# A change to a kernel

A Trainium2 kernel in raw Bass for eight cores. Each change is traced through the code before it is run; then its result is given, and at the end why.

## The inputs

From the reference program:

~~~python
kernel_name = 'mk_conv_seq_d1_conv_nchw192_8aa788'
_drawn_inputs = setup_inputs
def setup_inputs(seed: int = 0):
    np.random.seed(seed)
    _w = jnp.asarray
    def _rec_inputs():
        import jax
        import jax.numpy as jnp
        _gk = jax.random.key(seed)
        x = -0.0001538 + 1 * jax.random.normal(jax.random.fold_in(_gk, 1), (8, 192, 64, 64), jnp.float32)
        return x
    x = _rec_inputs()
    def _L0_conv_setup():
        import jax, jax.numpy as jnp
        import numpy as np
        LATENT = 96
        RDK = LATENT ** 0.5
        key = jax.random.key(seed)
        k1, k2, k3, k4, k5 = jax.random.split(key, 5)
        B, C, H, W = (8, 192, 64, 64)
        x = jax.random.normal(k1, (B, C, H, W), dtype=jnp.float32)
        Wt = jax.random.normal(k2, (3 * LATENT, C), dtype=jnp.float32) * 0.05
        bt = jax.random.normal(k3, (3 * LATENT,), dtype=jnp.float32) * 0.05
        Wd = jax.random.normal(k4, (C, LATENT), dtype=jnp.float32) * 0.05
        bd = jax.random.normal(k5, (C,), dtype=jnp.float32) * 0.05
        return {'x': x, 'Wt': Wt, 'bt': bt, 'Wd': Wd, 'bd': bd}
    _L0_conv_all = _L0_conv_setup()
    _L0_conv_in = {k: v for k, v in _L0_conv_all.items() if k in ('Wt', 'bt', 'Wd', 'bd', )}
    del _L0_conv_all
    return {
        "x": x,
        "L0_conv_Wt": _L0_conv_in["Wt"],
        "L0_conv_bt": _L0_conv_in["bt"],
        "L0_conv_Wd": _L0_conv_in["Wd"],
        "L0_conv_bd": _L0_conv_in["bd"],
    }
def setup_inputs(seed=0):
    import zlib
    import numpy as np
    out = dict(_drawn_inputs(seed))
    spreads = {}
    factors = {'L0_conv_Wt': 4.226}
    for name, (base, spread) in spreads.items():
        noise = np.random.default_rng([zlib.crc32(name.encode()), seed]).standard_normal(out[name].shape)
        drawn = base * np.exp(spread * noise) if base else spread * noise
        out[name] = jnp.asarray(drawn.astype(out[name].dtype))
    for name, factor in factors.items():
        out[name] = (out[name] * factor).astype(out[name].dtype)
    return out
~~~

## The kernel

This version passes the check below. Parts that the changes do not touch are left out, as marked.

~~~python
from contextlib import ExitStack
import numpy as np
import concourse.bass as bass
import concourse.mybir as mybir
from concourse.bass_utils import run_bass_kernel_spmd
F32 = mybir.dt.float32
F32R = mybir.dt.float32r
F16 = mybir.dt.float16
I32 = mybir.dt.int32
ALU = mybir.AluOpType
ACT = mybir.ActivationFunctionType
AX = mybir.AxisListType
P = 128
CHUNK = 512
def attention_conv_kernel(nc, x, x_parts, w_parts, wd, identity, out):
    C, N = x.shape
    L = wd.shape[0] - 1
    W3 = 3 * L
    R = C - P
    BIAS_LO = R + 32
    RB = BIAS_LO + 1
    HALVES = 2
    CH = C // HALVES
    CHUNKS = N // CHUNK
    QT = N // P
    KT = CHUNK // P
    MAXES = KT * CHUNKS
    V2 = 2 * L + 1
    ACC_STRIDE = CHUNK // 2
    HALF = CHUNK // 2
    END_ORDER = (1, 0)
    SCALE = float(L) ** -0.5
    P_SCALE_LOG = 10
    P_SHIFT = P_SCALE_LOG * float(np.log(2.0))
    C_LOG = int(np.ceil(np.log2(C)))
    QK_TOP_LOG = 11
    V_TOP_LOG = 14
    ROW_LOG = 15
    LS = L + 2
    LEAST = 2.0 ** -40
    EXPONENT_BITS = 0x7F800000
    KINDS = "qvk"
    WARM = 12
    WARM_BETWEEN = 6
    S_RING = 3
    FOUR = 4
    LO_AHEAD = 2
    M_RING = 2
    P_RING = 6
    LAG = 2
    IN_SECOND = (0, P - L - 2)
    IN_FIRST = (IN_SECOND[1], IN_SECOND[1] + P - L)
    THIRD = (IN_FIRST[1], L)
    THIRD_ROWS = THIRD[1] - THIRD[0]
    FIRST_QBS = (0, 2, 4, CHUNKS)
    FIRST = len(FIRST_QBS) - 1
    PASSES = [(0, KT * a, KT * b) for a, b in zip(FIRST_QBS, FIRST_QBS[1:])] + [(c, 0, QT) for c in range(1, CHUNKS)]
    LAST_PASS = len(PASSES) - 1
    BASE = [sum(end - first for _, first, end in PASSES[:p]) for p in range(len(PASSES) + 1)]
    TILES = BASE[-1]
    MAX_BASE = [b for b in BASE]
    PASS_OF = [p for p, (_, first, end) in enumerate(PASSES) for _ in range(first, end)]
    QK = [(name[0], int(name[1:])) for name in "k0 q0 q1 q2 q3 q4 q5 q6 q7 k1 k2 k5 k6 k7 k3 k4".split()]
    FROM_PSUM = 3
    RAW = [(name[0], int(name[1:])) for name in "v0 v1 q2 v2 q3 v3 q4 v4 q5 v5 k1 k2 q6 v6 q7 v7 k3 k4".split()]
    RAW_BANK = "m0 m1 a0 m0 a1 m1 a0 m0 a1 m1 a0 a1 a0 a1 a0 a1 a0 a1".split()
    TILES_MADE = [(name[0], int(name[1:])) for name in "k0 q0 q1 k5 k6 k7".split()]
    TILE_BANK = {"k0": "s0", "q0": "s1", "q1": "s2"}
    BY_BANK = [[u for u, name in enumerate(RAW_BANK) if name == of] for of in ("m0", "m1", "a0", "a1")]
    RAW_HEIR = {u: users[n - 1] for users in BY_BANK for n, u in enumerate(users) if n}
    Y_USES = [(name[0], int(name[1:])) for name in "v0 v1 v2 v3 v4 v5 v6 v7 f0 k5 k6 k7".split()]
    Y_AT = {(0, 2): ("v", 2), (0, 6): ("v", 3), (1, 1): ("v", 4), (1, 5): ("v", 5), (2, 1): ("v", 6), (2, 5): ("v", 7),
            (2, 9): ("k", 5), (2, 11): ("k", 6), (2, 13): ("k", 7)}
    FACTOR_AT = (2, 7)
    WD_AT = (3, 13)
    RAW_HI_AT = {(0, 0): ("q", 5), (0, 2): ("q", 6), (0, 4): ("q", 7), (0, 6): ("k", 1), (2, 7): ("k", 2),
                 (3, 9): ("k", 3), (3, 17): ("k", 4)}
    RAW_COPY_AT = {(0, 7): ("q", 4), (1, 2): ("q", 5), (1, 4): ("q", 6), (1, 6): ("q", 7), (2, 3): ("k", 1),
                   (2, 8): ("k", 2), (3, 10): ("k", 3), (3, 18): ("k", 4)}
    FIRST_RATES = (3, 5, 6, 6)
    EARLY_MAXES = 4
    AHEAD = 2
    MAX_AT = [{} for _ in PASSES]
    early = [(p, n) for p in range(1, FIRST) for n in range(BASE[p + 1] - BASE[p])] + [(FIRST, n) for n in range(MAXES)]
    early = early[EARLY_MAXES:]
    early_pairs = [(p, r) for p in range(FIRST) for r in range(0, BASE[p + 1] - BASE[p], 2)][:-AHEAD]
    for pair, rate in enumerate(FIRST_RATES):
        MAX_AT[0][2 * pair] = early[:rate]
        early = early[rate:]
    early_pairs = early_pairs[BASE[1] // 2:]
    for i, (p, r) in enumerate(early_pairs):
        MAX_AT[p][r] = early[i * len(early) // len(early_pairs):(i + 1) * len(early) // len(early_pairs)]
    end = BASE[FIRST] - BASE[FIRST - 1]
    for i in range(AHEAD):
        MAX_AT[FIRST - 1][end - 2 * AHEAD + 2 * i] = [(FIRST + 1, 2 * i), (FIRST + 1, 2 * i + 1)]
    FOURS = QT // FOUR
    def maxima_of_four(p, b):
        of, n = (p + 1, FOUR * (b + 1)) if b < FOURS - 1 else (p + 2, 0)
        return [(of, n + i) for i in range(FOUR)] if of <= LAST_PASS else []
    TURN_FOUR = 3
    PROJECT_FOURS = (4, 5)
    M_USES = [("max", n) for n in range(MAX_BASE[FIRST + 1] + FOUR)]
    for p in range(FIRST, LAST_PASS + 1):
        for b in range(FOURS):
            maxima = [("max", MAX_BASE[of] + n) for of, n in maxima_of_four(p, b)]
            M_USES += maxima[:-1]
            if b == TURN_FOUR and p < LAST_PASS:
                M_USES.append(("turn", p - FIRST))
            if b in PROJECT_FOURS and p < LAST_PASS:
                M_USES.append(("project", HALVES * (p - FIRST) + PROJECT_FOURS.index(b)))
            M_USES += maxima[-1:]
    M_USE_AT = {use: u for u, use in enumerate(M_USES)}
    def maxima_at(p, r):
        due = MAX_AT[p].get(r - r % 2, ())
        half = (len(due) + 3) // 2
        return due[r % 2:r % 2 + 1], due[2:half] if r % 2 == 0 else due[max(half, 2):]
    POOL_LO = list(range(BASE[1]))
    POOL_LO += [g for g in range(BASE[FIRST], TILES - 1) if (g - BASE[FIRST]) % FOUR == FOUR - 1]
    y_view = out.rearrange("(h c) n -> c h n", h=HALVES)
    x_view = x.rearrange("(h c) n -> c h n", h=HALVES)
    ctx = ExitStack()
    with ctx:
        def sb(name, shape, dt=F32):
            return ctx.enter_context(nc.sbuf_tensor(name, shape, dt))
        def bank(name):
            return ctx.enter_context(nc.psum_tensor(name, [P, CHUNK], F32))
        def sem(name):
            return ctx.enter_context(nc.semaphore(name))
        x_stage = sb("x_stage", [P, CHUNKS, 2, CHUNK])
        x_hi = sb("x_hi", [P, CHUNKS, 2, CHUNK], F32R)
        x_lo = sb("x_lo", [P, CHUNKS, 2, CHUNK], F32R)
        w_in = sb("w_in", [P, 3, W3])
        wd_in = sb("wd_in", [L + 1, C])
        wa_hi = sb("wa_hi", [P, W3], F32R)
        wa_lo = sb("wa_lo", [P, W3], F32R)
        wb_mix = sb("wb_mix", [P, W3], F32R)
        wb_bias = sb("wb_bias", [RB, W3], F32R)
        wd_hi = sb("wd_hi", [L + 1, C], F32R)
        wd_lo = sb("wd_lo", [L + 1, C], F32R)
        ident = sb("ident", [P, P])
        ones = sb("ones", [P, P])
        row_const = sb("row_const", [2, CHUNK], F16)
        x_part_max = sb("x_part_max", [P, CHUNKS])
        warm = sb("warm", [P, 1])
        stats = sb("stats", [P, P])
        stat_max = sb("stat_max", [P, 1])
        stat_diag = sb("stat_diag", [P, 3])
        stat_all = sb("stat_all", [P, 3])
        bound = sb("bound", [P, 1])
        inverse_bound = sb("inverse_bound", [P, 1])
        to_half = sb("to_half", [P, 1])
        v_to_half = sb("v_to_half", [P, 1])
        v_power = sb("v_power", [P, 1])
        s_scale = sb("s_scale", [P, 1])
        q_hi = sb("q_hi", [P, N], F16)
        q_lo = sb("q_lo", [P, N], F16)
        k_hi = sb("k_hi", [P, N + (FIRST - 1) * CHUNK], F16)
        k_lo = sb("k_lo", [P, N], F16)
        v_all = sb("v_all", [P, N])
        v_ops = sb("v_ops", [P, QT, V2 + 1], F16)
        v_copied = sb("v_copied", [P, KT, L])
        copied = sb("copied", [L, 3, CHUNK])
        part_max = sb("part_max", [P, KT, CHUNKS])
        neg_max = sb("neg_max", [P, KT])
        max_rows = sb("max_rows", [P, 2, KT], F16)
        minus_row = sb("minus_row", [LS, 1], F16)
        first_factor = sb("first_factor", [P, (FIRST - 1) * KT])
        acc_first = sb("acc_first", [P, FIRST - 1, KT, V2])
        p_hi = sb("p_hi", [P, P_RING, CHUNK], F16)
        p_lo = sb("p_lo", [P, P_RING, CHUNK], F16)
        acc_sb = sb("acc_sb", [P, KT, V2])
        inverse = sb("inverse", [P, KT])
        att = sb("att", [P, KT, L + 1])
        att_hi = sb("att_hi", [L + 1, CHUNK], F32R)
        att_lo = sb("att_lo", [L + 1, CHUNK], F32R)
        y_sb = x_stage[0:CH, CHUNKS - 2, :, :]
        q_third, k_third = (v_all[0:P // 2 + THIRD_ROWS, :].bitcast(F16)[:, half * N:(half + 1) * N] for half in range(2))
        p_full = x_stage[:, CHUNKS - 1, :, :]
        wa_in, wb_in, bias_in = (w_in[:, i, :] for i in range(3))
        s_bank = [bank(f"s_bank{i}") for i in range(S_RING)]
        acc_bank = [bank(f"acc_bank{i}") for i in range(2)]
        y_bank = bank("y_bank")
        m_bank = [bank(f"m_bank{i}") for i in range(M_RING)]
        by_name = {"s0": s_bank[0], "s1": s_bank[1], "s2": s_bank[2], "a0": acc_bank[0], "a1": acc_bank[1],
                   "m0": m_bank[0], "m1": m_bank[1]}
        later_s_bank = [s_bank[(BASE[FIRST] - S_RING + i) % S_RING] for i in range(S_RING)] + [y_bank]
        end_s_bank = m_bank
        end_turn_bank = [y_bank, m_bank[0]]
        end_y_bank = [s_bank[0:2], [s_bank[2], m_bank[1]]]
        wa_landed = sem("wa_landed")
        wb_landed = sem("wb_landed")
        bias_landed = sem("bias_landed")
        wd_landed = sem("wd_landed")
        ident_in = sem("ident_in")
        bias_rows = sem("bias_rows")
        x_ones_set = sem("x_ones_set")
        columns_set = sem("columns_set")
        w_hi_done = sem("w_hi_done")
        w_lo_done = sem("w_lo_done")
        x_in = [[sem(f"x_in{part}_{j}") for j in range(CHUNKS)] for part in range(2)]
        x_hi_done = sem("x_hi_done")
        xa_lo_done = sem("xa_lo_done")
        xb_lo_done = sem("xb_lo_done")
        x_max_done = sem("x_max_done")
        row_const_set = sem("row_const_set")
        q_rows_in = sem("q_rows_in")
        stat_done = sem("stat_done")
        stat_turned = sem("stat_turned")
        stat_spread = sem("stat_spread")
        scale_step = sem("scale_step")
        tile_made = sem("tile_made")
        raw_made = sem("raw_made")
        raw_out = sem("raw_out")
        tile_hi_done = sem("tile_hi_done")
        tile_lo_done = sem("tile_lo_done")
        tile_copied = sem("tile_copied")
        copy_lo_done = sem("copy_lo_done")
        v_turned = sem("v_turned")
        v_hi_done = sem("v_hi_done")
        v_copy_done = sem("v_copy_done")
        v_lo_done = sem("v_lo_done")
        wd_scaled = sem("wd_scaled")
        wd_hi_done = sem("wd_hi_done")
        wd_done = sem("wd_done")
        max_made = sem("max_made")
        max_taken = sem("max_taken")
        max_joined = sem("max_joined")
        max_rows_done = sem("max_rows_done")
        max_row_in = sem("max_row_in")
        keys_again = sem("keys_again")
        q_packed = sem("q_packed")
        k_packed = [sem(f"k_packed{c}") for c in range(CHUNKS)]
        factor_made = sem("factor_made")
        factor_done = sem("factor_done")
        first_joined = sem("first_joined")
        first_added = sem("first_added")
        s_made = sem("s_made")
        p_done = sem("p_done")
        p_lo_done = sem("p_lo_done")
        pool_lo_done = sem("pool_lo_done")
        pv_done = sem("pv_done")
        acc_out = [sem("acc_out0"), sem("acc_out1")]
        inverse_done = sem("inverse_done")
        acc_joined = sem("acc_joined")
        att_done = sem("att_done")
        att_turned = sem("att_turned")
        att_hi_done = sem("att_hi_done")
        att_lo_done = sem("att_lo_done")
# ... lines 249 to 265 left out
        HALVES_KNOWN = 7
        V_HALVES_KNOWN = 8
        S_SCALE_KNOWN = 9
        V_POWER_KNOWN = 10
        def half_cols(a):
            return slice(a * HALF, (a + 1) * HALF)
        def end_sums(s, c0, c1):
            return acc_bank[s // 2][:, (s % 2) * ACC_STRIDE + c0:(s % 2) * ACC_STRIDE + c1]
        def cols(j):
            return slice(j * CHUNK, (j + 1) * CHUNK)
        def pass_cols(p):
            return cols(p)
        def max_cols(p):
            return cols(0 if p < FIRST else p)
        def raw(kind, i):
            if kind == "v":
                return v_all[0:L, cols(i)]
            return x_stage[0:L, i - 2, 0, :] if kind == "q" else x_stage[0:L, i - 1, 1, :]
        def tile_bank(kind, i):
            name = f"{kind}{i}"
            if (kind, i) in RAW:
                return by_name[RAW_BANK[RAW.index((kind, i))]]
            return by_name[TILE_BANK[name]] if name in TILE_BANK else y_bank
        def wait_qk(eng, kind, i):
            u = QK.index((kind, i))
            if u < FROM_PSUM:
                eng.wait_ge(tile_lo_done, u + 1)
            else:
                eng.wait_ge(copy_lo_done, u - FROM_PSUM + 1)
        def s_of(g):
            if g >= BASE[LAST_PASS] and (g - BASE[LAST_PASS]) % (2 * FOUR) == 2 * FOUR - 1:
                return m_bank[1]
            return s_bank[g % S_RING] if g < BASE[FIRST] else later_s_bank[(g - BASE[FIRST]) % FOUR]
        def m_of(*use):
            return m_bank[M_USE_AT[use] % M_RING] if use in M_USE_AT else m_bank[0]
        def wait_m_free(eng, *use):
            if use not in M_USE_AT:
                eng.wait_ge(max_taken, MAXES * CHUNKS)
                eng.wait_ge(y_done, use[1] if use[0] == "project" else HALVES * use[1])
                return
            u = M_USE_AT[use]
            kind, n = M_USES[u - M_RING] if u >= M_RING else (None, 0)
# ... lines 308 to 313 left out
        def wait_later_s_free(eng, g):
            at = g - BASE[FIRST]
            of_last = g - BASE[LAST_PASS]
            if of_last == 2 * FOUR - 1:
                eng.wait_ge(max_taken, MAXES * CHUNKS)
                eng.wait_ge(y_done, HALVES * (CHUNKS - 2))
            elif of_last >= 2 * FOUR and of_last % FOUR == FOUR - 1:
                wait_s_free(eng, g - 2 * FOUR)
            elif at == FOUR - 1:
                eng.wait_ge(tile_copied, QK.index(("k", 7)) - FROM_PSUM + 1)
            else:
                wait_s_free(eng, g - (FOUR if at >= FOUR else S_RING))
        def wait_s_free(eng, g):
            if g in POOL_LO:
                eng.wait_ge(p_done, g + 1)
            else:
                eng.wait_ge(p_lo_done, g + 1 - sum(h <= g for h in POOL_LO))
        def wait_p_lo(eng, g):
            if g in POOL_LO:
                eng.wait_ge(pool_lo_done, POOL_LO.index(g) + 1)
            else:
                eng.wait_ge(p_lo_done, g + 1 - sum(h <= g for h in POOL_LO))
        def wait_y_free(eng, kind, i):
            at = Y_USES.index((kind, i))
            if at == 0:
                eng.wait_ge(scale_step, 3)
            elif Y_USES[at - 1][0] == "v":
                eng.wait_ge(v_copy_done, Y_USES[at - 1][1] + 1)
            elif Y_USES[at - 1][0] == "f":
                eng.wait_ge(factor_done, 1)
            else:
                eng.wait_ge(tile_copied, QK.index(Y_USES[at - 1]) - FROM_PSUM + 1)
        block = ctx.enter_context(nc.Block())
        @block.sync
        def _(sp):
            def load_x(j):
                for part in range(2):
                    sp.dma_start(x_stage[:, j, part, :], x_parts[:, part, cols(j)]).then_inc(x_in[part][j], 16)
            def move_max_rows(p):
                sp.wait_ge(max_rows_done, 2 * p + 2)
                for r in range(2):
                    rows = k_hi[L + r:L + r + 1, pass_cols(p)] if p < FIRST else k_lo[L + r:L + r + 1, cols(p - FIRST + 1)]
                    row = rows.rearrange("o (p t) -> o p t", t=KT)
                    sp.dma_start(row, max_rows[:, r, :]).then_inc(max_row_in, 16)
            def pack(hi, lo, third, hi_cols, at, landed):
                sp.dma_start(hi[L:P, hi_cols] if hi is k_hi else lo[L:P, at],
                             hi[IN_FIRST[0]:IN_FIRST[1], hi_cols]).then_inc(landed, 16)
                sp.dma_start(lo[LS:P, at] if hi is k_hi else hi[LS:P, at],
                             hi[IN_SECOND[0]:IN_SECOND[1], hi_cols]).then_inc(landed, 16)
                for half in range(2):
                    sp.dma_start(third[half * P // 2:half * P // 2 + THIRD_ROWS, at],
                                 hi[THIRD[0]:THIRD[1], hi_cols]).then_inc(landed, 16)
            def pack_q(half):
                sp.wait_ge(tile_hi_done, QK.index(("q", (half + 1) * CHUNKS // 2 - 1)) + 1)
                sp.wait_ge(v_turned, CHUNKS // 2)
                at = slice(half * N // 2, (half + 1) * N // 2)
                pack(q_hi, q_lo, q_third, at, at, q_packed)
            def pack_k(c):
                sp.wait_ge(tile_hi_done, QK.index(("k", c)) + 1)
                sp.wait_ge(v_turned, CHUNKS)
                pack(k_hi, k_lo, k_third, pass_cols(c + FIRST - 1), cols(c), k_packed[c])
            def load_x_res(c):
                if c >= 1:
                    sp.wait_ge(y_out, 16 * HALVES * c)
                else:
                    sp.wait_ge(xa_lo_done, CHUNKS - 1)
                    sp.wait_ge(xb_lo_done, CHUNKS - 1)
                    sp.wait_ge(x_max_done, CHUNKS - 1)
                sp.dma_start(y_sb[:, :, :], x_view[:, :, cols(c)]).then_inc(x_res_in, 16)
            def store_y(c):
                for h in range(HALVES):
                    sp.wait_ge(y_done, HALVES * c + h + 1)
                    sp.dma_start(y_view[:, h, cols(c)], y_sb[:, h, :]).then_inc(y_out, 16)
            sp.dma_start(w_in[:, 0, :], w_parts[:, 0, :]).then_inc(wa_landed, 16)
            for j in range(CHUNKS):
                load_x(j)
                if j == 2:
                    sp.dma_start(ident[:, :], identity).then_inc(ident_in, 16)
                if j == 4:
                    sp.wait_ge(row_const_set, 1)
                    rows = q_hi[L:LS, :].rearrange("r (j n) -> r j n", n=CHUNK)
                    sp.dma_start(rows, row_const[:, :].unsqueeze(1).broadcast_to([2, CHUNKS, CHUNK]))\
                        .then_inc(q_rows_in, 16)
            sp.dma_start(wd_in[:, :], wd).then_inc(wd_landed, 16)
            sp.wait_ge(tile_hi_done, 1)
            for p in range(1, FIRST):
                sp.dma_start(k_hi[0:L, pass_cols(p)], k_hi[0:L, pass_cols(0)]).then_inc(keys_again, 16)
            move_max_rows(0)
            load_x_res(0)
            for p in range(1, FIRST):
                move_max_rows(p)
                pack_q(p - 1)
            pack_k(1)
            for c in range(CHUNKS):
                if c + 1 < CHUNKS:
                    move_max_rows(c + FIRST)
                if c + 2 < CHUNKS:
                    pack_k(c + 2)
                if c >= 1:
                    store_y(c - 1)
                    load_x_res(c)
            for n, a in enumerate(END_ORDER):
                for h in range(HALVES):
                    sp.wait_ge(end_done, HALVES * n + h + 1)
                    at = slice((CHUNKS - 1) * CHUNK + a * HALF, (CHUNKS - 1) * CHUNK + (a + 1) * HALF)
                    sp.dma_start(y_view[:, h, at], y_sb[:, h, half_cols(a)]).then_inc(y_out, 16)
            sp.wait_ge(y_out, 16 * HALVES * (CHUNKS + 1))
        @block.gpsimd
        def _(pool):
            nc.gpsimd.memset(ones[:, :], 1.0).then_inc(columns_set, 1)
            nc.gpsimd.memset(stats[:, :], 0.0).then_inc(columns_set, 1)
            nc.gpsimd.memset(row_const[:, :], 2.0 ** ROW_LOG).then_inc(row_const_set, 1)
            pool.wait_ge(columns_set, 2)
            nc.gpsimd.memset(stats[:, 2:3], LEAST).then_inc(columns_set, 1)
            pool.wait_ge(columns_set, 3)
            nc.gpsimd.memset(x_lo[R:RB, :, 1, :].bitcast(F32), 1.0).then_inc(x_ones_set, 1)
            pool.wait_ge(x_ones_set, 1)
            nc.gpsimd.memset(v_ops[:, :, L:L + 1], 1.0).then_inc(columns_set, 1)
            pool.wait_ge(columns_set, 4)
            nc.gpsimd.memset(minus_row[L:LS, :], -2.0 ** ROW_LOG).then_inc(columns_set, 1)
            pool.wait_ge(columns_set, 5)
            for j in range(CHUNKS):
                pool.wait_ge(x_hi_done, 2 * j + 1)
                if j >= 1:
                    pool.wait_ge(xb_lo_done, j + 1)
                nc.gpsimd.tensor_tensor(x_lo[:, j, 0, :], x_stage[:, j, 0, :], x_hi[:, j, 0, :], ALU.subtract)\
                    .then_inc(xa_lo_done, 1)
            pool.wait_ge(xa_lo_done, CHUNKS)
            def copy_lo(kind, i):
                n = QK.index((kind, i)) - FROM_PSUM
                hi, lo = (q_hi, q_lo) if kind == "q" else (k_hi, k_lo)
                at = max_cols(i + FIRST - 1) if kind == "k" else cols(i)
                src = raw(kind, i) if (kind, i) in RAW else copied[:, i - 5, :]
                pool.wait_ge(tile_copied, n + 1)
                nc.gpsimd.tensor_tensor(lo[0:L, cols(i)], src, hi[0:L, at], ALU.subtract)\
                    .then_inc(copy_lo_done, 1)
            def copied_v_lo(i):
                tiles = slice(i * KT, (i + 1) * KT)
                pool.wait_ge(v_copy_done, i + 1)
                nc.gpsimd.tensor_tensor(v_ops[:, tiles, L + 1:V2], v_copied[:, :, :], v_ops[:, tiles, 0:L],
                                        ALU.subtract).then_inc(v_lo_done, 1)
            def pool_lo(g):
                n = POOL_LO.index(g)
                pool.wait_ge(p_done, g + 1)
                nc.gpsimd.tensor_tensor(p_lo[:, g % P_RING, :], p_full[:, n % 2, :], p_hi[:, g % P_RING, :],
                                        ALU.subtract).then_inc(pool_lo_done, 1)
            def first_parts(p):
                for half in range(2):
                    pool.wait_ge(acc_out[half], p + 1)
                nc.gpsimd.tensor_tensor(acc_first[:, p, :, 0:L], acc_first[:, p, :, 0:L], acc_first[:, p, :, L + 1:V2],
                                        ALU.add).then_inc(first_joined, 1)
            copied_v_lo(0)
            pool.wait_ge(max_rows_done, 2)
            copy_lo("q", 2)
            copy_lo("q", 3)
            copied_v_lo(1)
            pool_lo(0)
            pool_lo(1)
            pool_lo(2)
            copied_v_lo(2)
            pool_lo(3)
            pool_lo(4)
            pool_lo(5)
            copied_v_lo(3)
            pool_lo(6)
            pool_lo(7)
            first_parts(0)
            copy_lo("q", 4)
            copied_v_lo(4)
            copy_lo("q", 5)
            copy_lo("q", 6)
            copied_v_lo(5)
            copy_lo("q", 7)
            pool.wait_ge(wd_landed, 16)
            pool.wait_ge(scale_step, V_POWER_KNOWN)
            nc.gpsimd.tensor_tensor(wd_in[0:L, :], wd_in[0:L, :], v_power[0:L, :].broadcast_to([L, C]), ALU.mult)\
                .then_inc(wd_scaled, 1)
            first_parts(1)
            copied_v_lo(6)
            copy_lo("k", 1)
            copied_v_lo(7)
            pool.wait_ge(first_joined, FIRST - 1)
            pool.wait_ge(factor_done, 1)
            nc.gpsimd.tensor_tensor(acc_first[:, :, :, 0:L + 1].rearrange("p f s v -> p (f s) v"),
                                    acc_first[:, :, :, 0:L + 1].rearrange("p f s v -> p (f s) v"),
                                    first_factor[:, :].unsqueeze(2).broadcast_to([P, (FIRST - 1) * KT, L + 1]),
                                    ALU.mult).then_inc(first_joined, 1)
            copy_lo("k", 2)
            for c in range(CHUNKS - 1):
                lo_tiles = [g for g in POOL_LO if BASE[c + FIRST] <= g < BASE[c + FIRST + 1]]
                for g in lo_tiles[0:1]:
                    pool_lo(g)
                for half in range(2):
                    pool.wait_ge(acc_out[half], c + FIRST)
                nc.gpsimd.tensor_tensor(acc_sb[:, :, 0:L], acc_sb[:, :, 0:L], acc_sb[:, :, L + 1:V2], ALU.add)\
                    .then_inc(acc_joined, 1)
                pool.wait_ge(acc_joined, c + 1)
                if c == 0:
                    pool.wait_ge(first_joined, FIRST)
                    for p in range(FIRST - 1):
                        nc.gpsimd.tensor_tensor(acc_sb[:, :, 0:L + 1], acc_sb[:, :, 0:L + 1],
                                                acc_first[:, p, :, 0:L + 1], ALU.add).then_inc(first_added, 1)
                        pool.wait_ge(first_added, p + 1)
                    for g in lo_tiles[1:2]:
                        pool_lo(g)
                pool.wait_ge(inverse_done, c + 1)
                if c >= 1:
                    pool.wait_ge(att_turned, c)
                nc.gpsimd.tensor_tensor(att[:, :, :], acc_sb[:, :, 0:L + 1],
                                        inverse[:, :].unsqueeze(2).broadcast_to([P, KT, L + 1]), ALU.mult)\
                    .then_inc(att_done, 1)
                if c == 0:
                    for n, i in enumerate((5, 6, 7, 3, 4)):
                        for g in lo_tiles[2 + n:3 + n]:
                            if n == 4:
                                pool.wait_ge(max_rows_done, 2 * (c + FIRST) + 4)
                            pool_lo(g)
                        copy_lo("k", i)
                        if n == 1:
                            pool.wait_ge(wd_scaled, 1)
                            pool.wait_ge(wd_hi_done, 1)
                            nc.gpsimd.tensor_tensor(wd_lo[:, :], wd_in[:, :], wd_hi[:, :], ALU.subtract)\
                                .then_inc(wd_done, 1)
                    for g in lo_tiles[7:]:
                        pool_lo(g)
                else:
                    for n, g in enumerate(lo_tiles[1:], 1):
                        if n == FOURS - 2 and c + FIRST < LAST_PASS:
                            pool.wait_ge(max_rows_done, 2 * (c + FIRST) + 4)
                        pool_lo(g)
        @block.tensor
        def _(pe):
            def max_product(p, n):
                number = MAX_BASE[p] + n
                kt, qb = n % KT, PASSES[p][1] // KT + n // KT
                if p < FIRST and kt == 0:
                    pe.wait_ge(tile_hi_done, QK.index(("q", qb)) + 1)
                if p >= FIRST and n == 0:
                    pe.wait_ge(tile_hi_done, QK.index(("k", p - FIRST + 1)) + 1)
                if number < M_RING:
                    pe.wait_ge(raw_out, BY_BANK[number][-1] + 1)
                else:
                    wait_m_free(pe, "max", number)
                k = k_hi[0:L, max_cols(p)].rearrange("l (p t) -> l t p", t=KT)
                nc.tensor.matmul(m_of("max", number)[:, :], k[:, kt, :], q_hi[0:L, cols(qb)],
                                 start=True, stop=True).then_inc(max_made, 1)
            def multiply_ones(count):
                for _ in range(count):
                    nc.tensor.matmul(y_bank[:, 0:P], ones[:, :], ones[:, :], start=True, stop=True)
            def make_tile(kind, i, begin=0, end=5):
                s = slice(KINDS.index(kind) * L, (KINDS.index(kind) + 1) * L)
                first = (kind, i) == ("k", 0)
                o = tile_bank(kind, i)[0:L, :]
                if begin == 0:
                    if (kind, i) in RAW:
                        if RAW.index((kind, i)) in RAW_HEIR:
                            pe.wait_ge(raw_out, RAW_HEIR[RAW.index((kind, i))] + 1)
                    elif (kind, i) in Y_USES:
                        wait_y_free(pe, kind, i)
                    if first:
                        pe.wait_ge(w_hi_done, 1)
                    pe.wait_ge(x_hi_done, 2 * i + 1)
                    nc.tensor.matmul(o, wa_hi[:, s], x_hi[:, i, 0, :], start=True, stop=False)
                if begin <= 1 < end:
                    if first:
                        pe.wait_ge(w_lo_done, 1)
                    nc.tensor.matmul(o, wa_lo[:, s], x_hi[:, i, 0, :], start=False, stop=False)
                if begin <= 2 < end:
                    if first:
                        multiply_ones(WARM_BETWEEN)
                        pe.wait_ge(w_lo_done, 2)
                    pe.wait_ge(x_hi_done, 2 * i + 2)
                    nc.tensor.matmul(o, wb_mix[:, s], x_hi[:, i, 1, :], start=False, stop=False)
                if begin <= 3 < end:
                    if first:
                        pe.wait_ge(w_lo_done, 3)
                        pe.wait_ge(x_ones_set, 1)
                    pe.wait_ge(xb_lo_done, i + 1)
                    nc.tensor.matmul(o, wb_bias[:, s], x_lo[0:RB, i, 1, :], start=False, stop=False)
                if end == 5:
                    pe.wait_ge(xa_lo_done, i + 1)
                    nc.tensor.matmul(o, wa_hi[:, s], x_lo[:, i, 0, :], start=False, stop=True)\
                        .then_inc(raw_made if (kind, i) in RAW else tile_made, 1)
            def turn_stats():
                pe.wait_ge(ident_in, 16)
                pe.wait_ge(columns_set, 3)
                pe.wait_ge(stat_done, 3)
                nc.tensor.transpose(y_bank[:, 0:P], stats[:, :], ident[:, :]).then_inc(stat_turned, 1)
            def spread_stats():
                pe.wait_ge(scale_step, 2)
                nc.tensor.matmul(y_bank[:, P:P + 3], ones[:, :], stat_diag[:, :], start=True, stop=True)\
                    .then_inc(stat_spread, 1)
            def turn_v(i):
                pe.wait_ge(raw_out, RAW.index(("v", i)) + 1)
                wait_y_free(pe, "v", i)
                for t in range(KT):
                    q = slice(i * CHUNK + t * P, i * CHUNK + (t + 1) * P)
                    last = nc.tensor.transpose(y_bank[:, t * L:(t + 1) * L], v_all[0:L, q], ident[0:L, 0:L])
                last.then_inc(v_turned, 1)
            def first_drop():
                wait_y_free(pe, "f", 0)
                for n in range((FIRST - 1) * KT):
                    for p, sign in ((FIRST - 1, q_hi[L:LS, 0:1]), (n // KT, minus_row[L:LS, :])):
                        keys = slice(pass_cols(p).start + n % KT * P, pass_cols(p).start + (n % KT + 1) * P)
                        last = nc.tensor.matmul(y_bank[:, n:n + 1], k_hi[L:LS, keys], sign, start=p == FIRST - 1,
                                                stop=p < FIRST - 1)
                last.then_inc(factor_made, 1)
            def lo_scores(g):
                p = PASS_OF[g]
                c, first, _ = PASSES[p]
                t = first + g - BASE[p]
                if g >= S_RING:
                    wait_s_free(pe, g - S_RING)
                else:
                    pe.wait_ge(tile_lo_done, g + 1)
                if g == BASE[p]:
                    wait_qk(pe, "k", c)
                    if 1 <= p < FIRST:
                        pe.wait_ge(keys_again, 16 * (FIRST - 1))
                if c == 0 and t % KT == 0:
# ... lines 634 to 638 left out
            def full_scores(g, dst, begin, end, start, stop):
                p = PASS_OF[g]
                c = p - FIRST + 1
                t = g - BASE[p]
                q = slice(t * P, (t + 1) * P)
                nc.tensor.matmul(dst, q_lo[:, q], k_hi[:, pass_cols(p).start + begin:pass_cols(p).start + end],
                                 start=start, stop=False)
                last = nc.tensor.matmul(dst, q_hi[:, q], k_lo[:, c * CHUNK + begin:c * CHUNK + end], start=False,
                                        stop=stop)
                if stop:
                    last.then_inc(s_made if g < TILES - 1 else end_s_made, 1)
            def third_scores(g, half, dst, begin, end, start, stop):
                p = PASS_OF[g]
                c = p - FIRST + 1
                t = g - BASE[p]
                rows = slice(half * P // 2, half * P // 2 + THIRD_ROWS)
                last = nc.tensor.matmul(dst, q_third[rows, t * P:(t + 1) * P],
                                        k_third[rows, c * CHUNK + begin:c * CHUNK + end], start=start, stop=stop)
                if stop:
                    last.then_inc(s_made, 1)
            def later_waits(p):
                wait_qk(pe, "k", p - FIRST + 1)
                if p == FIRST:
                    pe.wait_ge(q_packed, 16 * 2 * FOUR)
                pe.wait_ge(k_packed[p - FIRST + 1], 16 * FOUR)
                pe.wait_ge(max_row_in, 32 * (p + 1))
            def hi_scores(g):
                p = PASS_OF[g]
                t = PASSES[p][1] + g - BASE[p]
                if g == 0:
                    pe.wait_ge(columns_set, 5)
                    pe.wait_ge(q_rows_in, 16)
                if g == BASE[p]:
                    pe.wait_ge(max_row_in, 32 * (p + 1))
                q = slice(t * P, (t + 1) * P)
                dst = s_bank[g % S_RING][:, :]
                nc.tensor.matmul(dst, q_hi[0:LS, q], k_hi[0:LS, pass_cols(p)], start=False, stop=True)\
                    .then_inc(s_made, 1)
            def key_sums(g, s):
# ... lines 678 to 684 left out
                for part, (parts, width) in enumerate((hi, lo) if starts else (lo, hi)):
                    last = nc.tensor.matmul(acc_bank[s // 2][:, a:a + width], parts[:, g % P_RING, k],
                                            v_ops[:, t, 0:width], start=(starts and s % 2 == 0 and part == 0),
                                            stop=(stops and s % 2 == 1 and part == 1), skip_group_check=True)
                return last
            def add_pv(g):
                p = PASS_OF[g]
# ... lines 692 to 703 left out
            def add_last_pv():
                for n, a in enumerate(END_ORDER):
                    pe.wait_ge(end_p_lo_done, n + 1)
                    for s in range(2 * a, 2 * a + 2):
                        last = key_sums(TILES - 1, s)
                    last.then_inc(end_pv_done, 1)
            def turn_att(c):
                pe.wait_ge(att_done, c + 1)
                wait_m_free(pe, "turn", c)
                for s in range(KT):
                    last = nc.tensor.transpose(m_of("turn", c)[0:L + 1, s * P:(s + 1) * P], att[:, s, :], ident[:, :])
                last.then_inc(att_turned, 1)
            def project(c, h):
                if h == 0:
                    pe.wait_ge(att_lo_done, c + 1)
                    if c == 0:
                        pe.wait_ge(wd_done, 1)
                wait_m_free(pe, "project", HALVES * c + h)
                s = slice(h * CH, (h + 1) * CH)
                o = m_of("project", HALVES * c + h)[0:CH, :]
                nc.tensor.matmul(o, wd_hi[:, s], att_hi[:, :], start=True, stop=False)
                nc.tensor.matmul(o, wd_lo[:, s], att_hi[:, :], start=False, stop=False)
                nc.tensor.matmul(o, wd_hi[:, s], att_lo[:, :], start=False, stop=True).then_inc(y_made, 1)
# ... lines 727 to 785 left out
            for p in range(FIRST, LAST_PASS + 1):
                for b in range(FOURS):
                    g0 = BASE[p] + FOUR * b
                    due = maxima_of_four(p, b)
                    sums = [g for g in range(g0 - FOUR, g0) if g >= BASE[FIRST] - LAG]
                    ends = g0 + FOUR == TILES
                    if b == 0:
                        later_waits(p)
                    for g in (g0, g0 + 1):
                        wait_later_s_free(pe, g)
                        full_scores(g, s_of(g)[:, :], 0, CHUNK, True, False)
                        if len(sums) < FOUR and g == g0:
                            add_pv(sums[0])
                            max_product(*due[0])
# ... lines 800 to 811 left out
                    else:
                        third_scores(g0 + 3, 1, s_of(g0 + 3)[:, :], 0, CHUNK, True, False)
                    if len(sums) == FOUR:
                        for of, i in due[0:1]:
                            max_product(of, i)
# ... lines 817 to 821 left out
                    for of, i in due[1:2]:
                        max_product(of, i)
                    if len(sums) < FOUR:
                        add_pv(sums[1])
                        max_product(*due[2])
                    if not ends:
                        full_scores(g0 + 3, s_of(g0 + 3)[:, :], 0, CHUNK, False, True)
                    if len(sums) == FOUR:
                        add_pv(sums[1])
                        for of, i in due[2:3]:
# ... lines 832 to 837 left out
                    for of, i in due[3:]:
                        max_product(of, i)
                    if len(sums) == FOUR:
                        add_pv(sums[3])
            for g in range(TILES - FOUR, TILES - 1):
                add_pv(g)
            add_last_pv()
# ... lines 845 to 863 left out
        def _(act):
# ... lines 865 to 867 left out
            def split_x(j, part):
                act.wait_ge(x_in[part][j], 16)
                nc.scalar.activation(x_hi[:, j, part, :], x_stage[:, j, part, :], ACT.Copy).then_inc(x_hi_done, 1)
            def tile_hi(kind, i):
                act.wait_ge(tile_made, TILES_MADE.index((kind, i)) + 1)
                src = tile_bank(kind, i)[0:L, :]
                dst = q_hi[0:L, cols(i)] if kind == "q" else k_hi[0:L, max_cols(i + FIRST - 1)]
                scale = half_scale
                nc.scalar.activation(dst, src, ACT.Copy, scale=scale).then_inc(tile_hi_done, 1)
                if QK.index((kind, i)) >= FROM_PSUM:
                    nc.scalar.activation(copied[:, i - 5, :], src, ACT.Copy, scale=scale).then_inc(tile_copied, 1)
            def raw_to_sbuf(kind, i):
                act.wait_ge(raw_made, RAW.index((kind, i)) + 1)
                if kind == "q":
                    act.wait_ge(xa_lo_done, i - 1)
                    act.wait_ge(x_max_done, i - 1)
                if kind == "k":
                    act.wait_ge(xb_lo_done, i)
                    act.wait_ge(x_max_done, i)
                nc.scalar.activation(raw(kind, i), tile_bank(kind, i)[0:L, :], ACT.Copy).then_inc(raw_out, 1)
            def raw_hi(kind, i):
                act.wait_ge(raw_out, RAW.index((kind, i)) + 1)
                dst = q_hi[0:L, cols(i)] if kind == "q" else k_hi[0:L, max_cols(i + FIRST - 1)]
                nc.scalar.activation(dst, raw(kind, i), ACT.Copy, scale=half_scale).then_inc(tile_hi_done, 1)
            def raw_copy(kind, i):
                act.wait_ge(tile_hi_done, QK.index((kind, i)) + 1)
                nc.scalar.activation(raw(kind, i), raw(kind, i), ACT.Copy, scale=half_scale).then_inc(tile_copied, 1)
            def turned_v_hi(i):
                act.wait_ge(v_turned, i + 1)
                src = y_bank[:, 0:KT * L].rearrange("p (t l) -> p t l", t=KT)
                if i == 0:
                    act.wait_ge(scale_step, V_HALVES_KNOWN)
                    nc.scalar.reg_load(v_half_scale, v_to_half[0:1, 0:1].bitcast(I32))
                scale = v_half_scale
                nc.scalar.activation(v_ops[:, i * KT:(i + 1) * KT, 0:L], src, ACT.Copy, scale=scale)\
                    .then_inc(v_hi_done, 1)
                if i >= 1:
                    act.wait_ge(v_lo_done, i)
                nc.scalar.activation(v_copied[:, :, :], src, ACT.Copy, scale=scale).then_inc(v_copy_done, 1)
            def acc_to_sbuf(p):
                act.wait_ge(pv_done, BASE[p + 1])
                if p >= FIRST:
                    act.wait_ge(att_done, p - FIRST + 1)
                dst = acc_sb if p >= FIRST - 1 else acc_first[:, p, :, :]
                nc.scalar.activation(dst[:, 0:2, :],
                                     acc_bank[0][:, :].rearrange("p (s v) -> p s v", s=2)[:, :, 0:V2], ACT.Copy)\
                    .then_inc(acc_out[0], 1)
            def turned_att_hi(c):
                act.wait_ge(att_turned, c + 1)
                if c >= 1:
                    act.wait_ge(y_made, HALVES * c)
                nc.scalar.activation(att_hi[:, :], m_of("turn", c)[0:L + 1, :], ACT.Copy).then_inc(att_hi_done, 1)
            def exponentials(g):
# ... lines 921 to 924 left out
                nc.scalar.activation(p_hi[:, g % P_RING, :], s, ACT.Exp, bias=P_SHIFT, scale=exp_scale)
                if g in POOL_LO:
                    n = POOL_LO.index(g)
                    if n >= 2:
                        act.wait_ge(pool_lo_done, n - 1)
# ... lines 930 to 933 left out
            def last_exponentials():
                g = TILES - 1
                act.wait_ge(pv_done, g - P_RING + 1)
                for n, a in enumerate(END_ORDER):
                    act.wait_ge(end_s_made, n + 1)
                    s = end_s_bank[a][:, 0:HALF]
                    nc.scalar.activation(p_hi[:, g % P_RING, half_cols(a)], s, ACT.Exp, bias=P_SHIFT, scale=exp_scale)
                    nc.scalar.activation(s, s, ACT.Exp, bias=P_SHIFT, scale=exp_scale).then_inc(end_p_done, 1)
# ... lines 942 to 977 left out
            act.wait_ge(xb_lo_done, CHUNKS)
            for g in range(TILES):
                p = PASS_OF[g]
                r = g - BASE[p]
                if g == TILES - 1:
                    last_exponentials()
                else:
                    exponentials(g)
                if p >= 1 and r == (LAG - 1 if p < FIRST else FOUR - 1):
                    acc_to_sbuf(p - 1)
                if (p, r) in Y_AT:
# ... lines 989 to 1001 left out
                if (p, r) == WD_AT:
                    act.wait_ge(wd_scaled, 1)
                    nc.scalar.activation(wd_hi[:, :], wd_in[:, :], ACT.Copy).then_inc(wd_hi_done, 1)
                if p >= FIRST and r == FOUR * TURN_FOUR + FOUR - 1:
                    turned_att_hi(p - FIRST)
            act.wait_ge(att_turned, CHUNKS - 1)
# ... lines 1008 to 1017 left out
        def _(dve):
            def take_max(p, n):
                number = MAX_BASE[p] + n
                kt, qb = n % KT, PASSES[p][1] // KT + n // KT
                dve.wait_ge(max_made, number + 1)
                nc.vector.tensor_reduce(part_max[:, kt, qb:qb + 1], m_of("max", number)[:, :], axis=AX.X,
                                        op=ALU.max).then_inc(max_taken, 1)
            def join_max(p):
                dve.wait_ge(max_taken, MAX_BASE[p + 1])
                nc.vector.tensor_reduce(neg_max[:, :], part_max[:, :, 0:PASSES[p][2] // KT], axis=AX.X, op=ALU.max,
                                        negate=True).then_inc(max_joined, 1)
            def split_max(p):
                dve.wait_ge(max_joined, p + 1)
                if p >= 1:
                    dve.wait_ge(max_row_in, 32 * p)
                nc.vector.tensor_scalar(max_rows[:, 0, :], neg_max[:, :], 2.0 ** -ROW_LOG, None, ALU.mult)\
                    .then_inc(max_rows_done, 1)
                dve.wait_ge(max_rows_done, 2 * p + 1)
                nc.vector.scalar_tensor_tensor(max_rows[:, 1, :], neg_max[:, :], 2.0 ** -ROW_LOG,
                                               max_rows[:, 0, :], ALU.mult, ALU.subtract).then_inc(max_rows_done, 1)
            def take_due(p, of, n):
                take_max(of, n)
                if p < FIRST and MAX_BASE[of] + n + 1 == MAX_BASE[of + 1]:
                    join_max(of)
                    split_max(of)
            def x_maximum(j):
                for part in range(2):
                    dve.wait_ge(x_in[part][j], 16)
                nc.vector.tensor_reduce(x_part_max[:, j:j + 1], x_stage[:, j, :, :], axis=AX.XY, op=ALU.max,
                                        apply_absolute_value=True).then_inc(x_max_done, 1)
            def weight_bounds():
                dve.wait_ge(wa_landed, 16)
                dve.wait_ge(columns_set, 3)
                nc.vector.tensor_reduce(stats[:, 1:2], w_in[:, 0:2, :], axis=AX.XY, op=ALU.max,
                                        apply_absolute_value=True).then_inc(stat_done, 1)
                nc.vector.tensor_reduce(stats[R:RB, 2:3], bias_in[R:RB, :], axis=AX.X, op=ALU.max,
                                        apply_absolute_value=True).then_inc(stat_done, 1)
            def xb_lo(j):
                dve.wait_ge(x_hi_done, 2 * j + 2)
                nc.vector.tensor_tensor(x_lo[0:R, j, 1, :], x_stage[0:R, j, 1, :], x_hi[0:R, j, 1, :], ALU.subtract)\
                    .then_inc(xb_lo_done, 1)
            def x_all_maximum():
                dve.wait_ge(x_max_done, CHUNKS)
                nc.vector.tensor_reduce(stats[:, 0:1], x_part_max[:, :], axis=AX.X, op=ALU.max).then_inc(stat_done, 1)
# ... lines 1062 to 1086 left out
            def held_lo(kind, i):
                u = QK.index((kind, i))
                hi, lo = (q_hi, q_lo) if kind == "q" else (k_hi, k_lo)
                dve.wait_ge(tile_hi_done, u + 1)
                nc.vector.scalar_tensor_tensor(lo[0:L, cols(i)], tile_bank(kind, i)[0:L, :],
                                               to_half[0:L, :], hi[0:L, cols(i)], ALU.mult,
                                               ALU.subtract).then_inc(tile_lo_done, 1)
            def acc_to_sbuf(p):
                dve.wait_ge(pv_done, BASE[p + 1])
                if p >= FIRST:
                    dve.wait_ge(att_done, p - FIRST + 1)
                dst = acc_sb if p >= FIRST - 1 else acc_first[:, p, :, :]
                nc.vector.tensor_copy(dst[:, 2:4, :],
                                      acc_bank[1][:, :].rearrange("p (s v) -> p s v", s=2)[:, :, 0:V2])\
                    .then_inc(acc_out[1], 1)
            def invert(c):
                if c == 0:
                    dve.wait_ge(first_added, FIRST - 1)
                else:
                    for half in range(2):
                        dve.wait_ge(acc_out[half], c + FIRST)
                nc.vector.reciprocal(inverse[:, :], acc_sb[:, :, L]).then_inc(inverse_done, 1)
            def turned_att_lo(c):
                dve.wait_ge(att_hi_done, c + 1)
                nc.vector.tensor_tensor(att_lo[:, :], m_of("turn", c)[0:L + 1, :], att_hi[:, :], ALU.subtract)\
                    .then_inc(att_lo_done, 1)
            def add_x(c, h):
                if h == 0:
                    dve.wait_ge(x_res_in, 16 * (c + 1))
                dve.wait_ge(y_made, HALVES * c + h + 1)
                nc.vector.tensor_tensor(y_sb[:, h, :], m_of("project", HALVES * c + h)[0:CH, :], y_sb[:, h, :],
                                        ALU.add).then_inc(y_done, 1)
            def lo_exponentials(g):
                dve.wait_ge(p_done, g + 1)
                nc.vector.tensor_tensor(p_lo[:, g % P_RING, :], s_of(g)[:, :], p_hi[:, g % P_RING, :],
                                        ALU.subtract).then_inc(p_lo_done, 1)
            def last_lo_exponentials():
                g = TILES - 1
                for n, a in enumerate(END_ORDER):
                    dve.wait_ge(end_p_done, n + 1)
                    nc.vector.tensor_tensor(p_lo[:, g % P_RING, half_cols(a)], end_s_bank[a][:, 0:HALF],
                                            p_hi[:, g % P_RING, half_cols(a)], ALU.subtract).then_inc(end_p_lo_done, 1)
# ... lines 1129 to 1161 left out
            for g in range(BASE[FIRST]):
# ... lines 1163 to 1167 left out
                if r == LAG - 1 and p >= 1:
                    acc_to_sbuf(p - 1)
                if g not in POOL_LO:
                    lo_exponentials(g)
                if r % 2:
                    for of, n in due[3:]:
                        take_due(p, of, n)
            for p in range(FIRST, LAST_PASS + 1):
                for b in range(FOURS):
                    g0 = BASE[p] + FOUR * b
                    due = maxima_of_four(p, b)
                    for of, n in due[0:1]:
# ... lines 1180 to 1191 left out
                    for of, n in due[3:]:
                        take_max(of, n)
                    if g0 + FOUR == TILES:
                        last_lo_exponentials()
                    elif g0 + 3 not in POOL_LO:
                        lo_exponentials(g0 + 3)
                    if b == 0:
# ... lines 1199 to 1231 left out
def build_program(C, N, L):
    nc = bass.Bass("TRN2", target_bir_lowering=False)
    shapes = {"x": [C, N], "x_parts": [P, 2, N], "w_parts": [P, 3, 3 * L], "wd": [L + 1, C], "identity": [P, P]}
    args = [nc.dram_tensor(n, s, F32, kind="ExternalInput").ap() for n, s in shapes.items()]
    out = nc.dram_tensor("y", [C, N], F32, kind="ExternalOutput").ap()
    attention_conv_kernel(nc, *args, out)
    return nc
def in_parts(rows):
    return np.stack([rows[:P], np.concatenate([rows[P:], rows[P:]])], axis=1)
def kernel(x, L0_conv_Wt, L0_conv_bt, L0_conv_Wd, L0_conv_bd):
    x = np.asarray(x)
    w, bt, wd, bd = (np.asarray(a) for a in (L0_conv_Wt, L0_conv_bt, L0_conv_Wd, L0_conv_bd))
    B, C, H, W = x.shape
# ... lines 1245 to 1253 left out
    r = run_bass_kernel_spmd(nc, in_maps, core_ids=list(range(B)))
    return np.stack([core["y"] for core in r.results]).reshape(B, C, H, W)
~~~

## The check

Each version is built for the chip and then run in the instruction-level simulator with its race detector on. The run must end, and the outputs must be finite and agree with the reference within bounds. A version can fail by a data race, a semaphore race, a deadlock, NaN or inf, wrong values, a read of memory that it has not written, or a refusal by the build. The simulator fills memory that was never written with NaN and refuses most reads of bytes that still belong to an earlier tile. The race detector takes semaphore waits and drains, with what follows from them, as order. Queue order serves between TensorE's matmuls and transposes, except in the row-tile case below; on another engine it does not order a compute instruction's write after an earlier compute instruction's read, whatever the distance. It also counts as data races, when nothing orders them, two engines on one PSUM bank and 32-partition quadrant, reads included; two matmuls from different row tiles of one tiling mode into one bank and quadrant; and two Pool instructions in which different Q7 cores both read or both write the same 16 partitions, the cores being counted from each operand's start partition. A wait on an engine's compute instruction covers its earlier compute instructions. Most reads of SBUF or PSUM bytes last written under another tensor's name are refused, padding included.

## Change 1, to the kernel above

~~~diff
--- before.py
+++ after.py
@@ -115,7 +115,7 @@
         half = (len(due) + 3) // 2
         return due[r % 2:r % 2 + 1], due[2:half] if r % 2 == 0 else due[max(half, 2):]
     POOL_LO = list(range(BASE[1]))
-    POOL_LO += [g for g in range(BASE[FIRST], TILES - 1) if (g - BASE[FIRST]) % FOUR == FOUR - 1]
+    POOL_LO += [g for g in range(BASE[FIRST], TILES - 1) if (g - BASE[FIRST]) % (2 * FOUR) == FOUR - 1]
     y_view = out.rearrange("(h c) n -> c h n", h=HALVES)
     x_view = x.rearrange("(h c) n -> c h n", h=HALVES)
     ctx = ExitStack()
~~~

### Trace

1. The diff has one hunk, in `POOL_LO`. The later Pool-owned tiles change from `(g - BASE[FIRST]) % 4 == 3` to `% 8 == 3`. This touches who writes `p_lo[:, g % P_RING, :]`, the `p_full` slot `n % 2`, whether `exp` is written back into the score bank, the counts on `p_lo_done` and `pool_lo_done`, and the slices of `lo_tiles` in the Pool program.

2. Numbers: L=96, N=4096, CHUNKS=8, QT=32, KT=4, FIRST=3. PASSES have sizes 8, 8, 16, then seven of 32. BASE = 0, 8, 16, 32, 64, ..., 256. LAST_PASS=9. Pass 3 formerly had Pool tiles 35, 39, 43, 47, 51, 55, 59, 63; it now has 35, 43, 51, 59. Tiles 39, 47, 55, 63 go to DVE.

3. Does DVE serve the moved tiles? `elif g0 + 3 not in POOL_LO: lo_exponentials(g0 + 3)` does so after `take_max` of `due[3:]`. For g=39 the PE wait is `p_lo_done >= 40 - 9 = 31`: 8 early Pool tiles plus 35 make 9. DVE has done 8..31 (24), 32, 33, 34 and 36, 37, 38, then 39, which is 31. The counts agree.

4. Are the score banks released properly? `wait_s_free` tests membership itself. Tile 39 uses `later_s_bank[3]`, which is `y_bank`, and tile 43 waits through `wait_s_free(eng, 39)` on `p_lo_done`. In the last pass, tiles at offsets 7, 15, 23 sit in `m_bank[1]`, and offset 15 waits for offset 7 by `g - 2 * FOUR`. Tile 251 has at=219, 219 % 8 = 3, so it stays with Pool. These close.

5. Is the `p_full` ring safe? Tile 51 is n=10, so ACT waits `pool_lo_done >= 9`, which covers tile 35 (n=8), the former user of slot 0. Indices are relative to the list, so the ring holds.

6. Which waits vanish? For c>=1, `enumerate(lo_tiles[1:], 1)` gives n=1..3, so `n == FOURS - 2` (6) is never met. At c=0 `lo_tiles[6:7]` is empty, so its `max_rows_done` wait goes too. `pool_lo` reads `p_full` and `p_hi` and writes `p_lo`, none of which `split_max` touches; its own `p_done` wait orders them.

7. Now the Pool order for c=0. First `pool_lo(35)`, the acc join, the two `first_added` adds, then `lo_tiles[1:2]`, now tile 43 rather than 39. `att` follows. `pool_lo(43)` needs `p_done >= 44`. Tile 43 is offset 11, in block b=2. The turn belongs to b=3 (TURN_FOUR), so `att_done` can still arrive in time.

8. Next the loop over (5, 6, 7, 3, 4). n=0: `lo_tiles[2:3]` is tile 51, `wait p_done >= 52`, then `copy_lo("k", 5)`. n=1: `lo_tiles[3:4]` is tile 59, `pool.wait_ge(p_done, 60)`, then `copy_lo("k", 6)`, and only then the `wd_lo` subtraction with `.then_inc(wd_done, 1)`. Formerly these two were 43 and 47, offsets 11 and 15, both ready by block 3. Tile 59 is offset 27, in block b=6 (tiles 56..59).

9. Who needs `wd_done`, and when? `project(0, 0)` does `if c == 0: pe.wait_ge(wd_done, 1)`. `PROJECT_FOURS = (4, 5)`, and M_USES puts ("project", 0) in block 4 ahead of that block's last maximum, ("project", 1) in block 5. The call line itself is left out, as is part of `wait_m_free`, but the bank sequence in M_USES fixes the place: the maxima of blocks 4 and 5 reuse the two `m_bank`s around these uses.

10. Can tile 59's scores be issued before `project(0, 0)`? PE is one in-order program. Scores of 56..59 are issued in block 6, after blocks 4 and 5. `p_done` reaches 60 only after ACT's exponential of 59, which needs those scores. Thus PE waits in block 4 for `wd_done`; Pool waits in front of it for `p_done >= 60`; ACT waits for scores that PE has not issued. `wd_done` has no other incrementer in the printed lines.

11. Does another engine break the cycle? ACT's `wd_hi` at (3, 13) proceeds but only satisfies a later Pool wait. DVE's `lo_exponentials` never increments `p_done`. The cycle stands on any timing. For c>=1 there is no `wd_done` wait, so later passes would have no such cycle.

12. Weighing: counts, banks and rings adapt to the new list, but the positional slices move `pool_lo(59)` in front of the single `wd_lo`, which the projection in block 4 requires. No race is found earlier in the traced code. The forecast is a deadlock in pass 3 among PE, ACT and Pool, certain on every schedule.

Verdict before the run: it deadlocks (chance of passing: 4 in 100).

### Result

The version deadlocked.

~~~text
DeadlockException: Deadlock detected!
simulate(): machine quiescent with 5 timeline(s) still parked — deadlock:
  Core 0: ACT waits for PE, PE waits for PL, PL waits for ACT.
  Core 0: ACT is stuck at I-5238 (EventSemaphore, just before kernel.py:925): s_made (Sem169) is 52 and must be >= 53. PE I-1643 (Matmult, kernel.py:655) would add 1, but comes 24 instructions after I-1619, where PE is stuck; 202 more instructions would add to it.
  Core 0: PE is stuck at I-1619 (EventSemaphore, just before kernel.py:724): wd_done (Sem149) is 0 and must be >= 1. PL I-333 (TensorTensor, kernel.py:535) would add 1, but comes 6 instructions after I-327, where PL is stuck.
  Core 0: PL is stuck at I-327 (EventSemaphore, just before kernel.py:458): p_done (Sem170) is 52 and must be >= 60. ACT I-5241 (Activation, kernel.py:933) would add 1, but comes 3 instructions after I-5238, where ACT is stuck; 202 more instructions would add to it.
  Core 0: DVE is stuck at I-6506 (EventSemaphore, just before kernel.py:1117): y_made (Sem182) is 0 and must be >= 1. PE I-1623 (Matmult, kernel.py:726) would add 1, but comes 4 instructions after I-1619, where PE is stuck; 13 more instructions would add to it.
  Core 0: SP is stuck at I-110 (EventSemaphore, just before kernel.py:357): max_rows_done (Sem153) is 8 and must be >= 10. DVE I-6546 (TensorScalarPtr, kernel.py:1033) would add 1, but comes 40 instructions after I-6506, where DVE is stuck; 11 more instructions would add to it.
~~~

## Trying a fix

Step 8 found this fault. `PL` sits at `p_done` 52, needing 60, which is `pool_lo(59)` ahead of `wd_lo`; `PE` sits at `wd_done` 0; `ACT` needs `s_made` 53. The positional slices must again place each remaining tile where the wider list had it.

~~~diff
--- before.py
+++ after.py
@@ -515,6 +515,4 @@
                                                 acc_first[:, p, :, 0:L + 1], ALU.add).then_inc(first_added, 1)
                         pool.wait_ge(first_added, p + 1)
-                    for g in lo_tiles[1:2]:
-                        pool_lo(g)
                 pool.wait_ge(inverse_done, c + 1)
                 if c >= 1:
@@ -525,5 +523,5 @@
                 if c == 0:
                     for n, i in enumerate((5, 6, 7, 3, 4)):
-                        for g in lo_tiles[2 + n:3 + n]:
+                        for g in lo_tiles[1 + n // 2:2 + n // 2] if n % 2 == 0 else ():
                             if n == 4:
                                 pool.wait_ge(max_rows_done, 2 * (c + FIRST) + 4)
@@ -539,5 +537,5 @@
                 else:
                     for n, g in enumerate(lo_tiles[1:], 1):
-                        if n == FOURS - 2 and c + FIRST < LAST_PASS:
+                        if n == FOURS // 2 - 1 and c + FIRST < LAST_PASS:
                             pool.wait_ge(max_rows_done, 2 * (c + FIRST) + 4)
                         pool_lo(g)
~~~

Pool now takes 43, 51 and 59 at n = 0, 2 and 4, so `wd_lo` follows only 43 and `wd_done` can arrive. The `max_rows_done` waits again precede offset 27 in passes 3 to 8. The new load lies on DVE: tiles such as 39 and 63 wait there for `p_done`, and its left-out order around `split_max` and `add_x` is the remaining risk, judged small because the bank waits test membership. Chance of passing: 88 in 100.

The patched version passed the check.

The run confirms that the cycle is gone and that the patched program has no race or other deadlock; the patched version was not run on a chip. It cures the fault and keeps all of the shorter `POOL_LO`. The slices and the moved `max_rows_done` test were run only together, so neither is proven alone. `for g in lo_tiles[7:]` now picks nothing and could be removed. The forecast's word on DVE order in left-out lines was a guess.

## Why change 1 failed

The deciding rule comes from the code: each engine's program runs in order, so a semaphore wait holds back every later increment of that program, and waits that close a cycle cannot end on any schedule. Before the change, `lo_tiles[3:4]` was tile 47, whose scores PE issues in block 3, ahead of the projection. A chip would hang too; the Trainium skill's page on debugging hangs lists an unsatisfiable set of semaphore waits as a cause.

The trace in hindsight. Steps 8 to 10 decided it, and they hold. Step 9 placed `project(0, 0)` from `M_USES`, since the call is left out; the message agrees with block 4, because 52 scores are exactly the tiles through that block, though the count alone does not tell the end of block 4 from the part of block 5 before its first finished scores. Step 7's doubt about `att_done` is settled, because PE got as far as the projection. Step 11's statement that later passes hold no such cycle is not run for the failing Pool order; the code supports it, as `wd_done` is awaited only at `c == 0`. The `max_rows_done` waits lost in step 6 stand again in the patched version, so their loss alone is not run.

To carry over. When a change thins a list that an in-order engine program slices by position, recompute which element each slice now picks, and check that its wait does not depend on a later instruction in the same program.
